# A change to a kernel

A Trainium2 kernel in raw Bass. Each change is traced through the code before it is run; then its result is given, and at the end why.

## The inputs

From the reference program:

~~~python
kernel_name = 'mk_gps_d1_gnn_r8_4f7cbd'
~~~

The reference program's inputs, by name, type and shape:

~~~text
x: float32 [6250, 256]
src: int32 [100000]
dst: int32 [100000]
edge_type_16: int32 [100000]
edge_weight1: float32 [100000, 1]
L0_gnn_weight: float32 [16, 256, 256]
L0_mix_Wqkv: float32 [256, 768]
L0_mix_Wproj: float32 [256, 256]
L0_mix_bproj: float32 [256]
L0_mix_ln_g: float32 [256]
L0_mix_ln_b: float32 [256]
L0_mix_Wg1: float32 [256, 64]
L0_mix_bg1: float32 [64]
L0_mix_Wg2: float32 [64, 256]
L0_mix_bg2: float32 [256]
L0_ffn_router_w: float32 [8, 256]
L0_ffn_w1: float32 [8, 256, 256]
L0_ffn_b1: float32 [8, 256]
L0_ffn_w2: float32 [8, 256, 256]
L0_ffn_b2: float32 [8, 256]
~~~

## The kernel

This version passes the check below. Parts that the changes do not touch are left out, as marked.

~~~python
from contextlib import ExitStack
import concourse.bass as bass
from concourse import mybir
ALU = mybir.AluOpType
ACT = mybir.ActivationFunctionType
AX = mybir.AxisListType
F32 = mybir.dt.float32
F32R = mybir.dt.float32r
I32 = mybir.dt.int32
U32 = mybir.dt.uint32
P = 128
EPS = 1e-5
HI, LO = 0, 1
PASSES = ((HI, HI), (LO, HI), (HI, LO))
class Tally:
    def __init__(self, sem):
        self.sem, self.n = sem, 0
    def inc(self, instruction):
        instruction.then_inc(self.sem, 1)
        self.n = self.n + 1
    def link(self, eng, instruction):
        self.inc(instruction)
        eng.wait_ge(self.sem, self.n)
def gps_layer(nc, x, src, dst, rel, norm, Wr, Wqkv, Wproj, bproj, ln_g, ln_b, Wg1, bg1, Wg2, bg2,
              router_w, w1, b1, w2, b2, out):
    N, C = x.shape
    E = src.shape[0]
    R = Wr.shape[0]
    X = router_w.shape[0]
    G = Wg1.shape[1]
    NT = -(-N // P)
    TAIL = N - (NT - 1) * P
    NP = NT // 2
    CC = C // P
    HEAD = C // 8
    NB = P // HEAD
    EPT = 16
    SUP = 4
    WIN = P
    STEP = 32
    SHIFT = 2
    ET = NT * EPT
    ER = 112
    EB = ET // ER
    PAD_DST = -100000
    VW = P + 1
    KVW = C + CC * VW
    WC = 4
    AHEAD = 2 * X
    FAR = 1 << 19
    SLOTS = 7
    RING = 16
    assert N * 16 == E and NT == 2 * NP + 1 and ET == EB * ER and NT % SLOTS == 0 and CC == 2
    table = nc.dram_tensor("table", [NT * P * R, C], F32).ap()
    kv_d = nc.dram_tensor("kv_d", [NT, P, KVW], F32).ap()
    xt_d = nc.dram_tensor("xt_d", [NT, P, 2 * C], F32).ap()
    hg_d = nc.dram_tensor("hg_d", [NT, G, P], F32).ap()
    dsl_d = nc.dram_tensor("dsl_d", [P, ET], F32).ap()
    gnn_d = nc.dram_tensor("gnn_d", [NT * P, C], F32).ap()
    ctx = ExitStack()
    with ctx:
        def sb(name, shape, dt, where=ctx):
            return where.enter_context(nc.sbuf_tensor(name, shape, dt))
        def sem(name):
            return ctx.enter_context(nc.semaphore(name))
        xres = sb("xres", [P, NT, C], F32)
        wreg = sb("wreg", [P, 2, 4, CC, WC, C], F32R)
        raw = sb("raw", [P, 2, CC * WC * C], F32)
        stg = sb("stg", [P, RING, C], F32)
        wproj = sb("wproj", [P, 2, CC, C], F32R)
        wqc = sb("wqc", [P, 2, CC, C], F32R)
        gidx = sb("gidx", [P, ET], I32)
        dpr = sb("dpr", [P, ET], F32)
        nrm = sb("nrm", [P, ET], F32)
        ident = sb("ident", [P, P], F32)
        ones = sb("ones", [P, P], F32)
# ... lines 77 to 109 left out
        mh = sb("mh", [P, 8, C], F32R, two)
        ml = sb("ml", [P, 8, C], F32R, two)
        sel = sb("sel", [P, 8, P], F32R, two)
# ... lines 113 to 116 left out
        idxcur = sb("idxcur", [P, 2 * EPT], I32, two)
        bank = [ctx.enter_context(nc.psum_tensor(f"bank{b}", [P, 512], F32)) for b in range(8)]
# ... lines 119 to 122 left out
        lo_i = raw[:, 1, 0:ET].bitcast(I32)
# ... lines 124 to 205 left out
        idx_cur = sem("idx_cur")
# ... lines 207 to 209 left out
        sel_done = sem("sel_done")
        edge_mm = sem("edge_mm")
        edge_add = sem("edge_add")
# ... lines 213 to 226 left out
        far_idx, far_dst, far_turn, far_row, far_uniq, far_in, far_msg, far_mm, far_sum, far_st, far_ld, far_x, \
            far_init = (sem("far_" + n) for n in ("idx", "dst", "turn", "row", "uniq", "in", "msg", "mm", "sum", "st",
                                                  "ld", "x", "init"))
        k_shift_diag = sem("k_shift_diag")
        kmb_mm = sem("kmb_mm")
        ctx_done = sem("ctx_done")
        wqc_done = sem("wqc_done")
        block = ctx.enter_context(nc.Block())
        def halves(t):
            return t.bitcast(F32)
        def edge_window(q):
            first = (STEP * q - WIN // 2) % P
            return dbl[:, (P - first) % P:(P - first) % P + P]
        def window_parts(q):
            return {0: [(64, 128, -1), (0, 64, 0)], 1: [(96, 128, -1), (0, 96, 0)],
                    2: [(0, 128, 0)], 3: [(32, 64, 0), (64, 128, 0), (0, 32, 1)]}[q]
        def apart(eng):
            eng.sem_inc(waited[eng_names.index(eng.engine)], 1)
        def first_phase_over(eng):
            eng.wait_ge(gnn_mm, 8 * NT)
            eng.wait_ge(bias_in, NT)
            eng.wait_ge(kmax_up, NT)
            eng.wait_ge(hgt_cp, NT)
            eng.wait_ge(kv_cp, 2 * NT)
            for b, n in ((0, NP + 1), (1, NP)):
                eng.wait_ge(xt_st[b], 16 * n)
                eng.wait_ge(kv_st[b], 16 * n)
                eng.wait_ge(hg_st[b], 16 * n)
        def adds_before(i, s):
            parts = sum(len(window_parts(q % 4)) for q in range(s))
            if isinstance(i, int) and i == 0 and s < 2:
                return s
            return 16 * i + parts - 2
        @block.sync
        def _(sp):
            sp.wait_ge(cleared, 1)
            for a, v in ((src_r, src), (rel_r, rel), (dst_r, dst), (norm_r, norm.rearrange("e a -> (e a)"))):
                a3 = a.rearrange("p (b e) -> p b e", b=EB)
                first = (ER - SHIFT) * P
                sp.dma_start(a3[SHIFT:ER, 0, :], v[0:first].rearrange("(p e) -> p e", e=P)).then_inc(edges_in, 16)
                mid = first + (EB - 2) * ER * P
                sp.dma_start(a3[:, 1:EB - 1, :], v[first:mid].rearrange("(b p e) -> p b e", p=ER, e=P)).then_inc(edges_in, 16)
                full = (E - mid) // P
                sp.dma_start(a3[0:full, EB - 1, :], v[mid:mid + full * P].rearrange("(p e) -> p e", e=P)).then_inc(edges_in, 16)
                sp.dma_start(a3[full:full + 1, EB - 1, 0:E - mid - full * P],
                             v[mid + full * P:E].rearrange("(a e) -> a e", a=1)).then_inc(edges_in, 16)
            sp.wait_ge(cleared, 2)
# ... lines 274 to 307 left out
            def load_slots(i):
                for s in range(SLOTS):
                    if not isinstance(i, int) or i > 0:
                        sp.wait_ge(ctx_mm, SLOTS * (i - 1) + s + 1)
                    sp.dma_start(slot[:, s, :], kv_d[bass.ds(SLOTS * i + s, 1)].rearrange("a p f -> (a p) f")
                                 ).then_inc(kv_in[s], 16)
# ... lines 314 to 317 left out
            def load_pair(p, nt):
                if not isinstance(p, int) or p > 0:
                    sp.wait_ge(proj_mm, p)
                sp.dma_start(halves(xtp[:, 0:nt, :]), xt_d[bass.ds(2 * p, nt)].rearrange("a p f -> p a f")).then_inc(xtp_in, 16)
                sp.dma_start(hgp[:, 0:nt, :], hg_d[bass.ds(2 * p, nt)].rearrange("a p f -> p a f")).then_inc(xtp_in, 16)
            def store_pair(p, nt):
                sp.wait_ge(y_add, 2 * X * p + X * nt + AHEAD)
                if nt == 2:
                    sp.dma_start(out[0:NP * 2 * P].rearrange("(a p) c -> p a c", p=P)[:, bass.ds(2 * p, 2), :],
                                 xres[:, bass.ds(2 * p, 2), :]).then_inc(out_st, 16)
                else:
                    sp.dma_start(out[(NT - 1) * P:N, :], xres[0:TAIL, NT - 1, :]).then_inc(out_st, 16)
            load_pair(0, 2)
            load_pair(1, 2)
# ... lines 332 to 340 left out
        def _(pool):
            pool.memset(ident[:], 0.0).then_inc(consts, 1)
            pool.memset(ones[:], 1.0).then_inc(consts, 1)
            pool.wait_ge(consts, 2)
            pool.affine_select(out=ident[:], in_=ident[:], compare_op=ALU.not_equal, fill=1.0, base=0,
                               pattern=[[-1, P]], channel_multiplier=1).then_inc(consts, 1)
            pool.iota(smallu[:, 0, :].bitcast(I32), pattern=[[1, X]], base=0, channel_multiplier=0).then_inc(consts, 1)
            pool.iota(raw[:, 0, 0:2 * P].bitcast(I32), pattern=[[0, 2], [1, P]], base=0,
                      channel_multiplier=0).then_inc(consts, 1)
            pool.iota(lo_i, pattern=[[STEP, ET // SUP], [0, SUP]], base=-WIN // 2,
                      channel_multiplier=0).then_inc(consts, 1)
            pool.wait_ge(consts, 6)
            pool.tensor_copy(iota8[:], smallu[:, 0, :].bitcast(I32)).then_inc(consts, 1)
            pool.tensor_copy(dbl[:], raw[:, 0, 0:2 * P].bitcast(I32)).then_inc(consts, 1)
            pool.dma_start(bpb[:], bproj.rearrange("(a c) -> a c", a=1).to_broadcast([P, C])).then_inc(bp_in, 16)
            pool.memset(half, -0.5).then_inc(consts, 1)
            pool.wait_ge(consts, 9)
            pool.wait_ge(cleared, 2)
            pool.wait_ge(bp_in, 16)
            pc = Tally(pool_chain)
            def load_x(i):
                pool.dma_start(xres[:, bass.ds(2 * i, 2), :],
                               x[0:NP * 2 * P].rearrange("(a p) c -> p a c", p=P)[:, bass.ds(2 * i, 2), :]
                               ).then_inc(x_in, 16)
            def load_tail():
                pool.dma_start(xres[0:TAIL, NT - 1, :], x[(NT - 1) * P:N, :]).then_inc(x_in, 16)
            def roots(k, i, b):
                pool.wait_ge(var_ready, k + 1)
                if not isinstance(i, int) or i > 0:
                    pool.wait_ge(hg_pre, k - 1)
                apart(pool)
                pc.link(pool, pool.tensor_scalar(ve[:, 0:1], mv[:, b, 1:2], EPS, None, ALU.add))
                pool.tensor_tensor(rstd[:, b:b + 1], ve[:, 0:1], half[:, 0:1], ALU.pow).then_inc(rstd_ready, 1)
                pool.wait_ge(rstd_ready, k + 1)
# ... lines 375 to 381 left out
                pool.tensor_tensor(xres[:, bass.ds(k, 1), :].rearrange("p a c -> p (a c)"),
                                   xres[:, bass.ds(k, 1), :].rearrange("p a c -> p (a c)"), bpb[:],
                                   ALU.add).then_inc(bias_in, 1)
            load_x(0)
            pool.wait_ge(x_in, 16)
# ... lines 387 to 411 left out
            with pool.If(far > 0):
# ... lines 413 to 416 left out
                pool.affine_select(out=f_low, in_=f_low, compare_op=ALU.is_gt, fill=0.0, base=0,
                                   pattern=[[-1, P]], channel_multiplier=1).then_inc(far_init, 1)
                pool.dma_start(f_dsl, dsl_d).then_inc(far_ld, 16)
                with pool.Fori(0, NT) as k:
# ... lines 421 to 423 left out
                with pool.Fori(0, ET) as t:
                    pool.tensor_copy(f_i[:, 0:1], gidx[:, bass.ds(t, 1)]).then_inc(far_idx, 1)
                    pool.wait_ge(far_idx, t + 1)
                    apart(pool)
                    pool.indirect_dma_start(stg[:, 0, :], None, table,
                                            bass.IndirectOffsetOnAxis(ap=f_i[:, 0:1], axis=0),
                                            bounds_check=NT * P * R - 1, oob_is_err=False).then_inc(far_in, 16)
                    pool.wait_ge(far_dst, t + 1)
                    apart(pool)
                    pool.indirect_dma_start(stg[:, 1, :], None, gnn_d,
                                            bass.IndirectOffsetOnAxis(ap=f_i[:, 1:2], axis=0),
                                            bounds_check=NT * P - 1, oob_is_err=False).then_inc(far_in, 16)
                    pool.wait_ge(far_sum, t + 1)
                    apart(pool)
                    pool.indirect_dma_start(gnn_d, bass.IndirectOffsetOnAxis(ap=f_i[:, 2:3], axis=0),
                                            stg[:, 2, :], None,
                                            bounds_check=NT * P - 1, oob_is_err=False).then_inc(far_st, 16)
                    pool.wait_ge(far_st, 16 * t + 16)
                with pool.Fori(0, NT) as k:
                    pool.dma_start(stg[:, 3:4, :], gnn_d.rearrange("(k p) c -> p k c", p=P)[:, bass.ds(k, 1), :]
                                   ).then_inc(far_ld, 16)
                    pool.wait_ge(far_x, k + 1)
            def gathers(i, groups):
                for s in range(groups):
                    if s % 4 == 0:
                        for g in range(4):
                            if not isinstance(i, int) or i > 0:
                                pool.wait_ge(gath[g], 64 * (2 * i - 1 + s // 4))
                        pool.tensor_copy(idxcur[:, s * SUP:(s + 4) * SUP],
                                         gidx[:, bass.ds((8 * i + s) * SUP, 4 * SUP)]).then_inc(idx_cur, 1)
                        pool.wait_ge(idx_cur, 2 * i + s // 4 + 1)
                    if s >= 4 or not isinstance(i, int) or i > 0:
                        pool.wait_ge(msg_lo, SUP * (8 * i + s - 3))
                        apart(pool)
                    for j in range(SUP):
                        pool.indirect_dma_start(
                            stg[:, (s % 4) * SUP + j, :], None, table,
                            bass.IndirectOffsetOnAxis(ap=idxcur[:, s * SUP + j:s * SUP + j + 1], axis=0),
                            bounds_check=NT * P * R - 1, oob_is_err=False).then_inc(gath[s % 4], 16)
                    if s == 0 and not (isinstance(i, int) and i < 2):
                        roots2(i - 2, 2)
            def roots2(p, nt):
                pool.wait_ge(var2_ready, 2 * p + nt)
                apart(pool)
                pc.link(pool, pool.tensor_scalar(ve[:, 0:nt], mv[:, 0:nt, 1], EPS, None, ALU.add))
                pool.tensor_tensor(rstd[:, 0:nt], ve[:, 0:nt], half[:, 0:nt], ALU.pow).then_inc(rstd2_ready, 1)
            gathers(0, 8)
            base = pc.n
            gathers(1, 8)
            with pool.Fori(2, NP) as i:
                pc.n = base + i - 2
                gathers(i, 8)
            pc.n = base + NP - 2
            gathers(NP, 4)
            roots2(NP - 1, 2)
            roots2(NP, 1)
        @block.scalar
        def _(act):
            chunks = [Wr[WC * n:WC * n + WC] for n in range(4)] + \
                     [w[WC * n:WC * n + WC] for w in (w1, w2) for n in range(2)]
            def load_chunk(n):
                for c in range(CC):
                    act.dma_start(raw[:, n % 2, :].rearrange("p (c r o) -> p c r o", c=CC, r=WC)[:, c],
                                  chunks[n].rearrange("r (c p) o -> p c r o", p=P)[:, c]).then_inc(raw_in[n % 2], 16)
            def split_hi(n):
                act.wait_ge(raw_in[n % 2], 32 * (n // 2 + 1))
                act.copy(wreg[:, HI, n % 4].rearrange("p c r o -> p (c r o)"), raw[:, n % 2, :]).then_inc(w_hi, 1)
# ... lines 491 to 495 left out
            act.wait_ge(setup_pe, 3)
            act.copy(nrm[:, 0:4 * ER], bank[4][:, 0:4 * ER]).then_inc(setup_act, 1)
            act.copy(nrm[:, 4 * ER:ET], bank[5][:, 0:ET - 4 * ER]).then_inc(setup_act, 1)
            act.wait_ge(mixw_in, 64)
            act.copy(wkvg[:, HI, :, 0:2 * C], wkv_raw[:]).then_inc(setup_act, 1)
# ... lines 501 to 509 left out
            def table_out(k, j):
                if j % 4 == 0:
                    if not isinstance(k, int) or k > 0:
                        act.wait_ge(tbl_st[j // 4], 16 * k)
                act.wait_ge(gnn_mm, 8 * k + j + 1)
                act.copy(stage[:, j // 4, (j % 4) * 512:(j % 4 + 1) * 512], bank[3 + j % 4][:]).then_inc(tbl_act, 1)
            def xt_high(k, i, b):
                act.wait_ge(xt_psum, k + 1)
                if not isinstance(i, int) or i > 0:
                    act.wait_ge(gnn_mm, 8 * k - 8)
                    act.wait_ge(xt_st[b], 16 * i)
                act.copy(xt[b][:, HI].rearrange("p c n -> p (c n)"), bank[0][:, 0:C]).then_inc(xt_hi, 1)
# ... lines 522 to 555 left out
            def exps(i):
                for s in range(SLOTS):
                    act.wait_ge(k_shift, SLOTS * i + s + 1)
                    act.activation(slot[:, s, 0:C], slot[:, s, 0:C], ACT.Exp).then_inc(k_exp, 1)
            with act.Fori(0, NT // SLOTS) as i:
# ... lines 561 to 564 left out
            def msgs(i, s, first):
                S = 8 * i + s
                act.wait_ge(gath[s % 4], 64 * (2 * i + s // 4 + 1))
                if s >= 2 or not first:
                    act.wait_ge(edge_mm, S - 1)
                for j in range(SUP):
                    act.activation(mh[:, (s % 2) * SUP + j, :], stg[:, (s % 4) * SUP + j, :], ACT.Copy,
                                   scale=nrm[:, bass.ds(SUP * S + j, 1)]).then_inc(msg_hi, 1)
            def cols2(t, n):
                return t.rearrange("p (c n) -> p c n", c=CC)[:, :, 0:n]
            def GATE(p, nt):
                act.wait_ge(gate_mm, p + 1)
                for c in range(CC):
                    act.activation(gate[:, c * 256:c * 256 + nt * P], bank[5][:, c * 256:c * 256 + nt * P], ACT.Tanh,
                                   bias=bg2h[:, c:c + 1], scale=0.5).then_inc(gate_act, 1)
                act.wait_ge(og_dve, p + 1)
                act.copy(og[:, HI, :, 0:nt * P], cols2(ogf, nt * P)).then_inc(og_hi, 1)
            def TURN(p, nt):
                act.wait_ge(tt_mm, p + 1)
                act.copy(tt[:, HI, :, 0:nt * P], cols2(bank[5][:], nt * P)).then_inc(tt_hi, 1)
            def LOGIT(p, nt):
                act.wait_ge(gap_dve, p + 1)
                act.activation(th[:, 0:nt], dlt[:, 0:nt], ACT.Tanh, scale=0.5).then_inc(gap_act, 1)
            def COMBT(p, nt):
                act.wait_ge(ct_mm, p + 1)
                act.copy(ct[:, 0:nt * P], bank[6][0:X, 0:nt * P]).then_inc(ct_act, 1)
            def LAYER1(p, nt, e):
                T = X * p + e
# ... lines 593 to 599 left out
                                   ACT.Gelu, bias=b1c[:, 2 * e + c:2 * e + c + 1]).then_inc(h_act, 1)
                act.wait_ge(h_act, 2 * T + 2)
                if e >= 2:
                    act.wait_ge(y_mm, T - 1)
                act.copy(ht[e % 2][:, HI, :, 0:nt * P], cols2(hf[e % 2], nt * P)).then_inc(h_hi, 1)
            def slot_of(i, s, groups, p1, n1, p2, n2):
                if s < groups:
                    msgs(i, s, isinstance(i, int) and i == 0)
                in_slot(s, p1, n1, p2, n2, GATE=GATE, TURN=TURN, LOGIT=LOGIT, COMBT=COMBT, LAYER1=LAYER1)
            run(act, slot_of, NP)
        @block.vector
        def _(dve):
            ch = Tally(dve_chain)
            dve.sem_inc(y_add, AHEAD)
            dve.memset(src_r, 0)
            dve.memset(rel_r, 0)
            dve.memset(dst_r, PAD_DST)
            dve.memset(norm_r, 0.0).then_inc(cleared, 1)
            dve.memset(vrow[:], 0.0)
            dve.memset(xres[96:P, NT - 1, :], 0.0)
            for b in range(2):
                for c in range(CC):
# ... lines 622 to 625 left out
            ch.inc(dve.scalar_tensor_tensor(out=erow[:, 0, :], in0=src_r, scalar=float(R), in1=rel_r,
                                            op0=ALU.mult, op1=ALU.add))
            ch.inc(dve.tensor_copy(erow[:, 1, :], dst_r))
            dve.wait_ge(setup_pe, 1)
            ch.inc(dve.tensor_copy(gidx[:, 0:4 * ER], bank[0][:, 0:4 * ER]))
            ch.inc(dve.tensor_copy(gidx[:, 4 * ER:ET], bank[1][:, 0:ET - 4 * ER]))
            dve.wait_ge(consts, 8)
            dve.wait_ge(setup_pe, 2)
            ch.inc(dve.tensor_tensor(dpr[:, 0:4 * ER], bank[2][:, 0:4 * ER], lo_i[:, 0:4 * ER], ALU.subtract))
            ch.link(dve, dve.tensor_tensor(dpr[:, 4 * ER:ET], bank[3][:, 0:ET - 4 * ER], lo_i[:, 4 * ER:ET], ALU.subtract))
            ch.link(dve, dve.tensor_scalar(mask, dpr[:], 0.0, None, ALU.is_lt))
            ch.link(dve, dve.scalar_tensor_tensor(out=mask, in0=dpr[:], scalar=PAD_DST / 2.0, in1=mask,
                                                  op0=ALU.is_gt, op1=ALU.mult))
# ... lines 639 to 667 left out
            def split_lo(n):
                dve.wait_ge(w_hi, n + 1)
                dve.tensor_tensor(wreg[:, LO, n % 4].rearrange("p c r o -> p (c r o)"), raw[:, n % 2, :],
                                  halves(wreg[:, HI, n % 4].rearrange("p c r o -> p (c r o)")),
                                  ALU.subtract).then_inc(w_lo, 1)
# ... lines 673 to 688 left out
            def table_out(k, j):
                if j % 4 == 1:
                    if not isinstance(k, int) or k > 0:
                        dve.wait_ge(tbl_st[j // 4], 16 * k)
                dve.wait_ge(gnn_mm, 8 * k + j + 1)
                dve.tensor_copy(stage[:, j // 4, (j % 4) * 512:(j % 4 + 1) * 512], bank[3 + j % 4][:]).then_inc(tbl_dve, 1)
            def xt_low(k, b):
                dve.wait_ge(xt_hi, k + 1)
                dve.tensor_tensor(xt[b][:, LO].rearrange("p c n -> p (c n)"), bank[0][:, 0:C],
                                  halves(xt[b][:, HI].rearrange("p c n -> p (c n)")), ALU.subtract).then_inc(xt_lo, 1)
            def tile_dve(k, i, b, rows, nxt):
# ... lines 700 to 703 left out
                dve.scalar_tensor_tensor(out=hgn[:, 0, :], in0=bank[2][:, 0:G], scalar=s2[:, b:b + 1], in1=g1b[:],
                                         op0=ALU.mult, op1=ALU.add).then_inc(hg_pre, 1)
                if nxt:
                    layer_norm(*nxt)
# ... lines 708 to 738 left out
            def shifts(i):
                for s in range(SLOTS):
                    dve.wait_ge(kv_in[s], 16 * i + 16)
                    dve.tensor_tensor(slot[:, s, 0:C], slot[:, s, 0:C], kmb[:], ALU.subtract).then_inc(k_shift, 1)
# ... lines 743 to 760 left out
            with dve.If(far > 0):
# ... lines 762 to 764 left out
                with dve.Fori(0, ET) as t:
# ... lines 766 to 768 left out
                    dve.tensor_copy(f_i[:, 1:2], dcol).then_inc(far_dst, 1)
                    dve.tensor_scalar(f_turn, ones[:], dcol, None, ALU.mult).then_inc(far_turn, 1)
                    dve.wait_ge(far_row, t + 1)
                    fch.link(dve, dve.tensor_scalar(f_same, bank[6][:, 0:P], dcol, None, ALU.is_equal))
                    fch.link(dve, dve.tensor_tensor(f_turn, f_same, f_low, ALU.mult))
                    fch.link(dve, dve.tensor_reduce(f_dup, f_turn, AX.X, ALU.add))
                    dve.scalar_tensor_tensor(out=f_i[:, 2:3], in0=f_dup, scalar=float(FAR), in1=dcol,
                                             op0=ALU.mult, op1=ALU.add).then_inc(far_uniq, 1)
                    dve.wait_ge(far_in, 32 * t + 32)
                    dve.tensor_scalar(stg[:, 3, :], stg[:, 0, :], nrm[:, bass.ds(t, 1)], None,
                                      ALU.mult).then_inc(far_msg, 1)
                    dve.wait_ge(far_mm, t + 1)
                    dve.wait_ge(far_uniq, t + 1)
                    dve.tensor_tensor(stg[:, 2, :], bank[7][:, 0:C], stg[:, 1, :], ALU.add).then_inc(far_sum, 1)
                with dve.Fori(0, NT) as k:
                    dve.wait_ge(far_ld, 16 * k + 16 * (NT + 2))
                    xk = xres[:, bass.ds(k, 1), :]
                    dve.tensor_tensor(xk, xk, stg[:, 3:4, :], ALU.add).then_inc(far_x, 1)
            with dve.Else():
                dve.sem_inc(dve_chain, 3 * ET)
            ch.n = ch.n + 3 * ET
            def msgs(i, s, first):
                S = 8 * i + s
                if s >= 2 or not first:
                    dve.wait_ge(edge_mm, S - 1)
                for j in range(SUP):
                    dve.tensor_scalar(sel[:, (s % 2) * SUP + j, :], edge_window(s % 4), dpr[:, bass.ds(SUP * S + j, 1)],
                                      None, ALU.is_equal).then_inc(sel_done, 1)
                for j in range(SUP):
                    m = (s % 2) * SUP + j
                    dve.wait_ge(msg_hi, SUP * S + j + 1)
                    dve.scalar_tensor_tensor(out=ml[:, m, :], in0=stg[:, (s % 4) * SUP + j, :],
                                             scalar=nrm[:, bass.ds(SUP * S + j, 1)], in1=halves(mh[:, m, :]),
                                             op0=ALU.mult, op1=ALU.subtract).then_inc(msg_lo, 1)
            def adds(i, s):
                dve.wait_ge(edge_mm, 8 * i + s + 1)
                if not (isinstance(i, int) and i == 0 and s == 0):
                    dve.wait_ge(edge_add, adds_before(i, s))
                for a, b, t in window_parts(s % 4):
                    if isinstance(i, int) and not 0 <= 2 * i + s // 4 + t < NT:
                        continue
                    k = 2 * i + s // 4 + t
                    xk = xres[a:b, bass.ds(k, 1), :].rearrange("p a c -> p (a c)")
                    dve.tensor_tensor(xk, bank[s % 2][a:b, 0:C], xk, ALU.add).then_inc(edge_add, 1)
            def cols2(t, n):
                return t.rearrange("p (c n) -> p c n", c=CC)[:, :, 0:n]
            def GATE(p, nt):
                n = nt * P
                dve.wait_ge(gate_act, 2 * p + 2)
                dve.wait_ge(out_mm, p + 1)
                dve.scalar_tensor_tensor(out=cols2(ogf, n), in0=cols2(gate, n), scalar=1.0,
                                         in1=cols2(bank[4][:], n), op0=ALU.add, op1=ALU.mult).then_inc(og_dve, 1)
            def GATE_LOW(p, nt):
                dve.wait_ge(og_hi, p + 1)
                dve.tensor_tensor(og[:, LO, :, 0:nt * P], cols2(ogf, nt * P),
                                  halves(og[:, HI, :, 0:nt * P]), ALU.subtract).then_inc(og_lo, 1)
            def STATS(p, nt):
                xp = xres[:, bass.ds(2 * p, nt), :]
                dve.wait_ge(proj_mm, p + 1)
                ch.link(dve, dve.tensor_tensor(xp, bank[4][:].rearrange("p (a c) -> p a c", a=2)[:, 0:nt], xp, ALU.add))
                apart(dve)
                for a in range(nt):
                    ch.inc(dve.bn_stats(stats[:, a, :], xres[:, bass.ds(2 * p + a, 1), :].rearrange("p a c -> p (a c)")))
                dve.wait_ge(dve_chain, ch.n)
                apart(dve)
                for a in range(nt):
                    dve.bn_aggr(mv[:, a, :], stats[:, a, :]).then_inc(var2_ready, 1)
            def NORM(p, nt):
                dve.wait_ge(rstd2_ready, p + 1)
                for a in range(nt):
                    dve.tensor_scalar(tn[:, a, :], xres[:, bass.ds(2 * p + a, 1), :].rearrange("p a c -> p (a c)"),
                                      mv[:, a, 0:1], rstd[:, a:a + 1], ALU.subtract, ALU.mult).then_inc(tn_dve, 1)
            def TURN_LOW(p, nt):
                dve.wait_ge(tt_hi, p + 1)
                dve.tensor_tensor(tt[:, LO, :, 0:nt * P], cols2(bank[5][:], nt * P),
                                  halves(tt[:, HI, :, 0:nt * P]), ALU.subtract).then_inc(tt_lo, 1)
            def LOGIT(p, nt):
                dve.wait_ge(logit_mm, p + 1)
                ch.link(dve, dve.tensor_copy(lg[:, 0:nt], bank[4][:, 0:nt * X].rearrange("p (a e) -> p a e", a=nt)))
                apart(dve)
                for a in range(nt):
                    ch.inc(dve.max(top[:, a, :], lg[:, a, :]))
                dve.wait_ge(dve_chain, ch.n)
                apart(dve)
                dve.tensor_tensor(dlt[:, 0:nt], top[:, 0:nt, 0], top[:, 0:nt, 1], ALU.subtract).then_inc(gap_dve, 1)
                for a in range(nt):
                    ch.inc(dve.max_index(smallu[:, a, :], top[:, a, :], lg[:, a, :]))
            def COMB(p, nt):
# ... lines 857 to 866 left out
                dve.wait_ge(y_add, 2 * X * p + AHEAD)
                dve.tensor_tensor(comb[:, 0:nt], cb2[:, 0:nt], lg[:, 0:nt], ALU.add).then_inc(comb_dve, 1)
                xp = xres[:, bass.ds(2 * p, nt), :]
                dve.tensor_tensor(xp, xp, tn[:, 0:nt], ALU.add).then_inc(acc_dve, 1)
            def BIAS2(p, nt):
                dve.wait_ge(b2_mm, p + 1)
                dve.wait_ge(acc_dve, p + 1)
                xp = xres[:, bass.ds(2 * p, nt), :]
                dve.tensor_tensor(xp, bank[7][:].rearrange("p (a c) -> p a c", a=2)[:, 0:nt], xp,
                                  ALU.add).then_inc(b2_add, 1)
            def LOW(p, nt, e):
                n = nt * P
                dve.wait_ge(h_hi, X * p + e + 1)
                dve.tensor_tensor(ht[e % 2][:, LO, :, 0:n], cols2(hf[e % 2], n),
                                  halves(ht[e % 2][:, HI, :, 0:n]), ALU.subtract).then_inc(h_lo, 1)
            def ADD(p, nt, e):
                dve.wait_ge(y_mm, X * p + e + 1)
                if e == 0:
                    dve.wait_ge(b2_add, p + 1)
                else:
                    dve.wait_ge(y_add, 2 * X * p + nt * e + AHEAD)
                for a in range(nt):
                    xk = xres[:, bass.ds(2 * p + a, 1), :].rearrange("p a c -> p (a c)")
                    dve.scalar_tensor_tensor(out=xk, in0=bank[6 + e % 2][:, a * C:(a + 1) * C],
                                             scalar=comb[:, a, e:e + 1], in1=xk, op0=ALU.mult,
                                             op1=ALU.add).then_inc(y_add, 1)
            def slot_of(i, s, groups, p1, n1, p2, n2):
                if not isinstance(i, int) and s == 0:
                    ch.n = ch.base + CHAIN2 * (i - 2)
                if s < groups:
                    msgs(i, s, isinstance(i, int) and i == 0)
                if s == 0 and not (isinstance(i, int) and i == 0):
                    if groups:
                        adds(i - 1, 7)
                elif 0 < s <= groups:
                    adds(i, s - 1)
                in_slot(s, p1, n1, p2, n2, GATE=GATE, GATE_LOW=GATE_LOW, STATS=STATS, NORM=NORM, TURN_LOW=TURN_LOW,
                        LOGIT=LOGIT, COMB=COMB, BIAS2=BIAS2, LOW=LOW, ADD=ADD)
            def before_loop():
                ch.base = ch.n
            def after_loop():
                ch.n = ch.base + CHAIN2 * (NP - 2)
            run(dve, slot_of, NP, before_loop, after_loop)
        @block.tensor
        def _(pe):
            pe.wait_ge(consts, 8)
            for a, (rows, at, need) in enumerate(((erow[:, 0, :], 0, 1), (erow[:, 1, :], 2, 2), (norm_r, 4, 2))):
                pe.wait_ge(dve_chain, need)
                for j in range(EB):
                    mm = pe.transpose(bank[at + j // 4][:, (j % 4) * ER:(j % 4 + 1) * ER],
                                      rows[:, j * P:(j + 1) * P], ident[0:ER, 0:ER])
                mm.then_inc(setup_pe, 1)
            pe.wait_ge(mixw_in, 64)
# ... lines 920 to 931 left out
            for c in range(CC):
                pe.matmul(bank[5][:, 0:G], lnbb[:, c, :], wg1_raw[:, c, :], start=(c == 0), stop=False)
            pe.matmul(bank[5][:, 0:G], ones[0:1, :], bg1r, start=False, stop=True)
            pe.matmul(bank[5][0:1, G:G + 1], cnt, ones[:, 0:1], start=True, stop=True).then_inc(setup_pe, 1)
            def three(dst, stat, mov, k0=0, chunks=CC):
                n = 0
                for c in range(chunks):
                    for a, b in PASSES:
                        mm = pe.matmul(dst, stat(a, c), mov(b, c), start=(n == 0), stop=(n == 3 * chunks - 1))
                        n += 1
                return mm
            def turn(k, b):
                pe.wait_ge(xn_ready, k + 1)
                if not isinstance(k, int) or k > 0:
                    pe.wait_ge(xt_lo, k)
                for c in range(CC):
                    mm = pe.transpose(bank[0][:, c * P:(c + 1) * P], xn[b][:, c * P:(c + 1) * P], ident[:])
                mm.then_inc(xt_psum, 1)
            def relations(k, b, j):
                if j % 2 == 0:
                    if j >= 4 or not isinstance(k, int) or k > 0:
                        pe.wait_ge(tbl_act, 4 * k + j // 2 - 1)
                else:
                    if j >= 4 or not isinstance(k, int) or k > 0:
                        pe.wait_ge(tbl_dve, 4 * k + (j - 3) // 2)
                w = 2 * (j % 2)
                three(bank[3 + j % 4][:], lambda a, c: xt[b][:, a, c, :],
                      lambda h, c: wreg[:, h, j // 2, c, w:w + 2, :].rearrange("p r o -> p (r o)")).then_inc(gnn_mm, 1)
# ... lines 960 to 984 left out
            with pe.Fori(1, NP) as i:
                tile_pe(2 * i, i, 0, (2 * i + 1, 1))
                tile_pe(2 * i + 1, i, 1, (2 * i + 2, 0))
            tile_pe(NT - 1, NP, 0, None)
            pe.wait_ge(kmax_up, NT)
            for c in range(CC):
# ... lines 991 to 993 left out
            pe.matmul(bank[1][:, 0:C], ones[:], dg[:], start=True, stop=True).then_inc(kmb_mm, 1)
            def contexts(i, first, last):
                for s in range(SLOTS):
                    pe.wait_ge(k_exp, SLOTS * i + s + 1)
                    rows = TAIL if last and s == SLOTS - 1 else P
                    for c in range(CC):
                        mm = pe.matmul(bank[2 + c][:, 0:VW], slot[0:rows, s, c * P:(c + 1) * P],
                                       slot[0:rows, s, C + c * VW:C + (c + 1) * VW],
                                       start=(first and s == 0), stop=(last and s == SLOTS - 1))
                    mm.then_inc(ctx_mm, 1)
            contexts(0, True, False)
            with pe.Fori(1, NT // SLOTS - 1) as i:
                contexts(i, False, False)
            contexts(NT // SLOTS - 1, False, True)
            pe.wait_ge(ctx_done, CC * NB)
            for d in range(CC):
                for c in range(CC):
                    mm = pe.matmul(bank[4][:, d * C + c * P:d * C + (c + 1) * P], wqt[:, c, d * P:(d + 1) * P],
                                   ctxbd[:, c, :], start=True, stop=True)
            mm.then_inc(setup_pe, 1)
            def edges(i, s, first):
                S = 8 * i + s
                if s >= 2 or not first:
                    pe.wait_ge(edge_add, adds_before(i, s - 1) if s >= 1 else adds_before(i - 1, 7))
                pe.wait_ge(sel_done, SUP * S + SUP)
                for j in range(SUP):
                    m = (s % 2) * SUP + j
                    pe.wait_ge(msg_lo, SUP * S + j + 1)
                    pe.matmul(bank[s % 2][:, 0:C], sel[:, m, :], mh[:, m, :], start=(j == 0), stop=False)
                    mm = pe.matmul(bank[s % 2][:, 0:C], sel[:, m, :], ml[:, m, :], start=False, stop=(j == SUP - 1))
                mm.then_inc(edge_mm, 1)
            def OUT(p, nt):
                n = nt * P
                pe.wait_ge(xtp_in, 32 * p + 32)
                if not isinstance(p, int) or p > 0:
                    pe.wait_ge(gap_dve, p)
                    pe.wait_ge(tt_lo, p)
                for v in range(CC):
                    mm = three(bank[4][:, v * 256:v * 256 + n], lambda a, c: wqc[:, a, c, v * P:(v + 1) * P],
                               lambda h, c: xtp[:, 0:nt, h * C + c * P:h * C + (c + 1) * P])
                mm.then_inc(out_mm, 1)
                for v in range(CC):
                    mm = pe.matmul(bank[5][:, v * 256:v * 256 + n], wg2[:, v * P:(v + 1) * P],
                                   hgp[:, 0:nt, :].rearrange("p a n -> p (a n)"), start=True, stop=True)
                mm.then_inc(gate_mm, 1)
            def PROJ(p, nt):
                pe.wait_ge(og_lo, p + 1)
                for a in range(nt):
                    mm = three(bank[4][:, a * C:(a + 1) * C], lambda h, c: og[:, h, c, a * P:(a + 1) * P],
                               lambda h, c: wproj[:, h, c, :])
                mm.then_inc(proj_mm, 1)
            def TURN(p, nt):
                pe.wait_ge(tn_dve, 2 * p + nt)
                for a in range(nt):
                    for c in range(CC):
                        mm = pe.transpose(bank[5][:, c * 256 + a * P:c * 256 + (a + 1) * P],
                                          tn[:, a, c * P:(c + 1) * P], ident[:])
                mm.then_inc(tt_mm, 1)
            def LOGIT(p, nt):
                pe.wait_ge(tt_lo, p + 1)
                for a in range(nt):
                    for m in range(2 * CC):
                        h, c = m // CC, m % CC
                        mm = pe.matmul(bank[4][:, a * X:(a + 1) * X], halves(tt[:, h, c, a * P:(a + 1) * P]),
                                       rwt[:, c, :], start=(m == 0), stop=(m == 2 * CC - 1))
                mm.then_inc(logit_mm, 1)
            def COMBT(p, nt):
                pe.wait_ge(comb_dve, p + 1)
                for a in range(nt):
                    mm = pe.transpose(bank[6][0:X, a * P:(a + 1) * P], comb[:, a, :], ident[:])
                mm.then_inc(ct_mm, 1)
            def BIAS2(p, nt):
                pe.wait_ge(ct_act, p + 1)
                for a in range(nt):
                    mm = pe.matmul(bank[7][:, a * C:(a + 1) * C], ct[:, a * P:(a + 1) * P], b2s[:],
                                   start=True, stop=True)
                mm.then_inc(b2_mm, 1)
            def LAYER1(p, nt, e):
                n = nt * P
                if e == 0:
                    pe.wait_ge(y_add, 2 * X * p + AHEAD)
                    pe.wait_ge(tt_lo, p + 1)
                else:
                    if e >= 2:
                        pe.wait_ge(h_act, 2 * (X * p + e) - 2)
# ... lines 1079 to 1083 left out
            def LAYER2(p, nt, e):
                pe.wait_ge(h_lo, X * p + e + 1)
                if e >= 2:
                    pe.wait_ge(y_add, 2 * X * p + nt * (e - 1) + AHEAD)
                elif e == 1:
                    pe.wait_ge(b2_add, p + 1)
                for a in range(nt):
                    mm = three(bank[6 + e % 2][:, a * C:(a + 1) * C], lambda h, c: ht[e % 2][:, h, c, a * P:(a + 1) * P],
                               lambda h, c: wreg[:, h, 2 + e // WC, c, e % WC, :])
                mm.then_inc(y_mm, 1)
            def slot_of(i, s, groups, p1, n1, p2, n2):
                in_slot(s, p1, n1, p2, n2, OUT=OUT, PROJ=PROJ, TURN=TURN, LOGIT=LOGIT, COMBT=COMBT, BIAS2=BIAS2,
                        LAYER1=LAYER1, LAYER2=LAYER2)
                if s < groups:
                    edges(i, s, isinstance(i, int) and i == 0)
            pe.wait_ge(dve_chain, FLAG_READY)
            far = pe.value_load(flag[0:1, 0:1], min_val=0, max_val=NT * P * R)
            with pe.If(far > 0):
                with pe.Fori(0, ET) as t:
                    pe.wait_ge(far_turn, t + 1)
                    pe.transpose(bank[6][:, 0:P], f_turn, ident[:]).then_inc(far_row, 1)
                    pe.wait_ge(far_msg, t + 1)
                    pe.matmul(bank[7][:, 0:C], f_same, stg[:, 3, :], start=True, stop=True).then_inc(far_mm, 1)
            pe.wait_ge(wqc_done, 1)
            run(pe, slot_of, NP)
EDGE_PREP = 13
WG1_READY = EDGE_PREP + 7
FLAG_READY = WG1_READY + 2
MIXW_READY = FLAG_READY + 3
CHAIN2 = 15
SLOTS_OF_PAIR = (
    ("-COMB", "-LAYER1 0", "-COMBT", "-LOW 0", "-LAYER1 1", "-BIAS2", "-LOW 1"),
    ("-LAYER2 0", "-LAYER1 2", "+OUT", "-ADD 0", "-LOW 2"),
    ("-LAYER2 1", "-LAYER1 3", "+GATE", "-LAYER2 2", "-ADD 1", "+GATE_LOW", "-LOW 3"),
# ... lines 1118 to 1120 left out
    ("+TURN", "-LAYER2 7", "+TURN_LOW", "-ADD 7"),
    ("+LOGIT",),
)
def in_slot(s, p1, n1, p2, n2, **steps):
    for entry in SLOTS_OF_PAIR[s]:
        name, *expert = entry[1:].split()
        p, nt = (p1, n1) if entry[0] == "+" else (p2, n2)
        if nt and name in steps:
            steps[name](p, nt, *map(int, expert))
def run(eng, slot_of, pairs, before_loop=None, after_loop=None):
    for s in range(8):
        slot_of(0, s, 8, None, 0, None, 0)
    for s in range(8):
        slot_of(1, s, 8, 0, 2, None, 0)
    if before_loop:
        before_loop()
    with eng.Fori(2, pairs) as i:
        for s in range(8):
            slot_of(i, s, 8, i - 1, 2, i - 2, 2)
    if after_loop:
        after_loop()
    for s in range(8):
        slot_of(pairs, s, 4, pairs - 1, 2, pairs - 2, 2)
    for s in range(8):
        slot_of(pairs + 1, s, 0, pairs, 1, pairs - 1, 2)
    for s in range(8):
        slot_of(pairs + 2, s, 0, None, 0, pairs, 1)
_INS = ['x', 'src', 'dst', 'edge_type_16', 'edge_weight1', 'L0_gnn_weight', 'L0_mix_Wqkv', 'L0_mix_Wproj',
        'L0_mix_bproj', 'L0_mix_ln_g', 'L0_mix_ln_b', 'L0_mix_Wg1', 'L0_mix_bg1', 'L0_mix_Wg2', 'L0_mix_bg2',
        'L0_ffn_router_w', 'L0_ffn_w1', 'L0_ffn_b1', 'L0_ffn_w2', 'L0_ffn_b2']
def kernel(**inputs):
    import numpy as _np
    import concourse.bacc as _bacc
    from concourse import mybir as _mybir
    from concourse.bass_utils import run_bass_kernel_spmd as _run
    nc = _bacc.Bacc("TRN2", target_bir_lowering=False, num_devices=1, dynamic_dma_scratch_size=8192)
    arrays, args = {}, []
    for name in _INS:
        a = _np.ascontiguousarray(inputs[name])
        arrays[f"in_{name}"] = a
        args.append(nc.dram_tensor(f"in_{name}", a.shape, _mybir.dt.from_np(a.dtype), kind="ExternalInput").ap())
    args.append(nc.dram_tensor("out_x", inputs["x"].shape, _mybir.dt.float32, kind="ExternalOutput").ap())
    gps_layer(nc, *args)
    r = _run(nc, [arrays], core_ids=[0])
    return r.results[0]["out_x"]
~~~

## The check

Each version is built for the chip and then run in the instruction-level simulator with its race detector on. The run must end, and the outputs must be finite and agree with the reference within bounds. A version can fail by a data race, a semaphore race, a deadlock, NaN or inf, wrong values, a read of memory that it has not written, or a refusal by the build. The simulator fills memory that was never written with NaN and refuses most reads of bytes that still belong to an earlier tile.

## Change 1, to the kernel above

~~~diff
--- before.py
+++ after.py
@@ -37,11 +37,12 @@
     EPT = 16
     SUP = 4
     WIN = P
-    STEP = 32
-    SHIFT = 2
-    ET = NT * EPT
-    ER = 112
-    EB = ET // ER
+    STEP = 64
+    SHIFT = 4
+    TAIL_GROUPS = EPT // SUP + 1
+    ER = 99
+    EB = 8
+    ET = ER * EB
     PAD_DST = -100000
     VW = P + 1
     KVW = C + CC * VW
@@ -50,7 +51,8 @@
     FAR = 1 << 19
     SLOTS = 7
     RING = 16
-    assert N * 16 == E and NT == 2 * NP + 1 and ET == EB * ER and NT % SLOTS == 0 and CC == 2
+    assert N * EPT == E and NT == 2 * NP + 1 and NT % SLOTS == 0 and CC == 2
+    assert -(-E // P) + SHIFT <= (8 * NP + TAIL_GROUPS) * SUP <= ET and 4 * EB * P == RING * C
     table = nc.dram_tensor("table", [NT * P * R, C], F32).ap()
     kv_d = nc.dram_tensor("kv_d", [NT, P, KVW], F32).ap()
     xt_d = nc.dram_tensor("xt_d", [NT, P, 2 * C], F32).ap()
@@ -238,8 +240,7 @@
             first = (STEP * q - WIN // 2) % P
             return dbl[:, (P - first) % P:(P - first) % P + P]
         def window_parts(q):
-            return {0: [(64, 128, -1), (0, 64, 0)], 1: [(96, 128, -1), (0, 96, 0)],
-                    2: [(0, 128, 0)], 3: [(32, 64, 0), (64, 128, 0), (0, 32, 1)]}[q]
+            return [(0, 128, 0)] if q else [(64, 128, -1), (0, 64, 0)]
         def apart(eng):
             eng.sem_inc(waited[eng_names.index(eng.engine)], 1)
         def first_phase_over(eng):
@@ -252,11 +253,8 @@
                 eng.wait_ge(xt_st[b], 16 * n)
                 eng.wait_ge(kv_st[b], 16 * n)
                 eng.wait_ge(hg_st[b], 16 * n)
-        def adds_before(i, s):
-            parts = sum(len(window_parts(q % 4)) for q in range(s))
-            if isinstance(i, int) and i == 0 and s < 2:
-                return s
-            return 16 * i + parts - 2
+        def adds_before(i, u):
+            return 6 * i + 3 * (u // 2) + 2 * (u % 2) - 1
         @block.sync
         def _(sp):
             sp.wait_ge(cleared, 1)
@@ -347,7 +345,7 @@
             pool.iota(smallu[:, 0, :].bitcast(I32), pattern=[[1, X]], base=0, channel_multiplier=0).then_inc(consts, 1)
             pool.iota(raw[:, 0, 0:2 * P].bitcast(I32), pattern=[[0, 2], [1, P]], base=0,
                       channel_multiplier=0).then_inc(consts, 1)
-            pool.iota(lo_i, pattern=[[STEP, ET // SUP], [0, SUP]], base=-WIN // 2,
+            pool.iota(lo_i, pattern=[[STEP, ET // (2 * SUP)], [0, 2 * SUP]], base=-WIN // 2,
                       channel_multiplier=0).then_inc(consts, 1)
             pool.wait_ge(consts, 6)
             pool.tensor_copy(iota8[:], smallu[:, 0, :].bitcast(I32)).then_inc(consts, 1)
@@ -449,8 +447,9 @@
                         for g in range(4):
                             if not isinstance(i, int) or i > 0:
                                 pool.wait_ge(gath[g], 64 * (2 * i - 1 + s // 4))
-                        pool.tensor_copy(idxcur[:, s * SUP:(s + 4) * SUP],
-                                         gidx[:, bass.ds((8 * i + s) * SUP, 4 * SUP)]).then_inc(idx_cur, 1)
+                        n = min(4, groups - s) * SUP
+                        pool.tensor_copy(idxcur[:, s * SUP:s * SUP + n],
+                                         gidx[:, bass.ds((8 * i + s) * SUP, n)]).then_inc(idx_cur, 1)
                         pool.wait_ge(idx_cur, 2 * i + s // 4 + 1)
                     if s >= 4 or not isinstance(i, int) or i > 0:
                         pool.wait_ge(msg_lo, SUP * (8 * i + s - 3))
@@ -474,7 +473,7 @@
                 pc.n = base + i - 2
                 gathers(i, 8)
             pc.n = base + NP - 2
-            gathers(NP, 4)
+            gathers(NP, TAIL_GROUPS)
             roots2(NP - 1, 2)
             roots2(NP, 1)
         @block.scalar
@@ -606,7 +605,7 @@
                 if s < groups:
                     msgs(i, s, isinstance(i, int) and i == 0)
                 in_slot(s, p1, n1, p2, n2, GATE=GATE, TURN=TURN, LOGIT=LOGIT, COMBT=COMBT, LAYER1=LAYER1)
-            run(act, slot_of, NP)
+            run(act, slot_of, NP, TAIL_GROUPS)
         @block.vector
         def _(dve):
             ch = Tally(dve_chain)
@@ -791,25 +790,25 @@
                 S = 8 * i + s
                 if s >= 2 or not first:
                     dve.wait_ge(edge_mm, S - 1)
-                for j in range(SUP):
-                    dve.tensor_scalar(sel[:, (s % 2) * SUP + j, :], edge_window(s % 4), dpr[:, bass.ds(SUP * S + j, 1)],
-                                      None, ALU.is_equal).then_inc(sel_done, 1)
+                dve.tensor_tensor(sel[:, (s % 2) * SUP:(s % 2 + 1) * SUP, :],
+                                  edge_window(s // 2 % 2).unsqueeze(1).to_broadcast([P, SUP, P]),
+                                  dpr[:, bass.ds(SUP * S, SUP)].unsqueeze(2).to_broadcast([P, SUP, P]),
+                                  ALU.is_equal).then_inc(sel_done, 1)
                 for j in range(SUP):
                     m = (s % 2) * SUP + j
                     dve.wait_ge(msg_hi, SUP * S + j + 1)
                     dve.scalar_tensor_tensor(out=ml[:, m, :], in0=stg[:, (s % 4) * SUP + j, :],
                                              scalar=nrm[:, bass.ds(SUP * S + j, 1)], in1=halves(mh[:, m, :]),
                                              op0=ALU.mult, op1=ALU.subtract).then_inc(msg_lo, 1)
-            def adds(i, s):
-                dve.wait_ge(edge_mm, 8 * i + s + 1)
-                if not (isinstance(i, int) and i == 0 and s == 0):
-                    dve.wait_ge(edge_add, adds_before(i, s))
-                for a, b, t in window_parts(s % 4):
-                    if isinstance(i, int) and not 0 <= 2 * i + s // 4 + t < NT:
+            def adds(i, u):
+                dve.wait_ge(edge_mm, 8 * i + min(2 * u + 2, TAIL_GROUPS if isinstance(i, int) and i == NP else 8))
+                if not (isinstance(i, int) and i == 0 and u == 0):
+                    dve.wait_ge(edge_add, adds_before(i, u))
+                for a, b, t in window_parts(u % 2):
+                    if isinstance(i, int) and not 0 <= 2 * i + u // 2 + t < NT:
                         continue
-                    k = 2 * i + s // 4 + t
-                    xk = xres[a:b, bass.ds(k, 1), :].rearrange("p a c -> p (a c)")
-                    dve.tensor_tensor(xk, bank[s % 2][a:b, 0:C], xk, ALU.add).then_inc(edge_add, 1)
+                    xk = xres[a:b, bass.ds(2 * i + u // 2 + t, 1), :].rearrange("p a c -> p (a c)")
+                    dve.tensor_tensor(xk, bank[u % 2][a:b, 0:C], xk, ALU.add).then_inc(edge_add, 1)
             def cols2(t, n):
                 return t.rearrange("p (c n) -> p c n", c=CC)[:, :, 0:n]
             def GATE(p, nt):
@@ -895,18 +894,17 @@
                     ch.n = ch.base + CHAIN2 * (i - 2)
                 if s < groups:
                     msgs(i, s, isinstance(i, int) and i == 0)
-                if s == 0 and not (isinstance(i, int) and i == 0):
-                    if groups:
-                        adds(i - 1, 7)
-                elif 0 < s <= groups:
-                    adds(i, s - 1)
+                if s == 0 and groups and not (isinstance(i, int) and i == 0):
+                    adds(i - 1, 3)
+                elif s % 2 == 0 and 0 < s <= groups or s == groups:
+                    adds(i, (s - 1) // 2)
                 in_slot(s, p1, n1, p2, n2, GATE=GATE, GATE_LOW=GATE_LOW, STATS=STATS, NORM=NORM, TURN_LOW=TURN_LOW,
                         LOGIT=LOGIT, COMB=COMB, BIAS2=BIAS2, LOW=LOW, ADD=ADD)
             def before_loop():
                 ch.base = ch.n
             def after_loop():
                 ch.n = ch.base + CHAIN2 * (NP - 2)
-            run(dve, slot_of, NP, before_loop, after_loop)
+            run(dve, slot_of, NP, TAIL_GROUPS, before_loop, after_loop)
         @block.tensor
         def _(pe):
             pe.wait_ge(consts, 8)
@@ -1011,16 +1009,18 @@
                     mm = pe.matmul(bank[4][:, d * C + c * P:d * C + (c + 1) * P], wqt[:, c, d * P:(d + 1) * P],
                                    ctxbd[:, c, :], start=True, stop=True)
             mm.then_inc(setup_pe, 1)
-            def edges(i, s, first):
+            def edges(i, s, groups, first):
                 S = 8 * i + s
-                if s >= 2 or not first:
-                    pe.wait_ge(edge_add, adds_before(i, s - 1) if s >= 1 else adds_before(i - 1, 7))
-                pe.wait_ge(sel_done, SUP * S + SUP)
+                u = s // 2
+                if s % 2 == 0 and (u >= 2 or not first):
+                    pe.wait_ge(edge_add, adds_before(i, u - 1) if u else adds_before(i - 1, 3))
+                pe.wait_ge(sel_done, S + 1)
                 for j in range(SUP):
                     m = (s % 2) * SUP + j
                     pe.wait_ge(msg_lo, SUP * S + j + 1)
-                    pe.matmul(bank[s % 2][:, 0:C], sel[:, m, :], mh[:, m, :], start=(j == 0), stop=False)
-                    mm = pe.matmul(bank[s % 2][:, 0:C], sel[:, m, :], ml[:, m, :], start=False, stop=(j == SUP - 1))
+                    pe.matmul(bank[u % 2][:, 0:C], sel[:, m, :], mh[:, m, :], start=(s % 2 == 0 and j == 0), stop=False)
+                    mm = pe.matmul(bank[u % 2][:, 0:C], sel[:, m, :], ml[:, m, :], start=False,
+                                   stop=(j == SUP - 1 and (s % 2 == 1 or s == groups - 1)))
                 mm.then_inc(edge_mm, 1)
             def OUT(p, nt):
                 n = nt * P
@@ -1095,7 +1095,7 @@
                 in_slot(s, p1, n1, p2, n2, OUT=OUT, PROJ=PROJ, TURN=TURN, LOGIT=LOGIT, COMBT=COMBT, BIAS2=BIAS2,
                         LAYER1=LAYER1, LAYER2=LAYER2)
                 if s < groups:
-                    edges(i, s, isinstance(i, int) and i == 0)
+                    edges(i, s, groups, isinstance(i, int) and i == 0)
             pe.wait_ge(dve_chain, FLAG_READY)
             far = pe.value_load(flag[0:1, 0:1], min_val=0, max_val=NT * P * R)
             with pe.If(far > 0):
@@ -1105,7 +1105,7 @@
                     pe.wait_ge(far_msg, t + 1)
                     pe.matmul(bank[7][:, 0:C], f_same, stg[:, 3, :], start=True, stop=True).then_inc(far_mm, 1)
             pe.wait_ge(wqc_done, 1)
-            run(pe, slot_of, NP)
+            run(pe, slot_of, NP, TAIL_GROUPS)
 EDGE_PREP = 13
 WG1_READY = EDGE_PREP + 7
 FLAG_READY = WG1_READY + 2
@@ -1127,7 +1127,7 @@
         p, nt = (p1, n1) if entry[0] == "+" else (p2, n2)
         if nt and name in steps:
             steps[name](p, nt, *map(int, expert))
-def run(eng, slot_of, pairs, before_loop=None, after_loop=None):
+def run(eng, slot_of, pairs, tail_groups, before_loop=None, after_loop=None):
     for s in range(8):
         slot_of(0, s, 8, None, 0, None, 0)
     for s in range(8):
@@ -1140,7 +1140,7 @@
     if after_loop:
         after_loop()
     for s in range(8):
-        slot_of(pairs, s, 4, pairs - 1, 2, pairs - 2, 2)
+        slot_of(pairs, s, tail_groups, pairs - 1, 2, pairs - 2, 2)
     for s in range(8):
         slot_of(pairs + 1, s, 0, pairs, 1, pairs - 1, 2)
     for s in range(8):
~~~

### Trace

1. Hunks in order.
- Constants: STEP 64, SHIFT 4, TAIL_GROUPS = 16//4+1 = 5, ER 99, EB 8, ET 792; two asserts.
- `window_parts` and `adds_before` now go by pairs of groups (u = s//2).
- The `lo_i` iota has pattern [[64, ET//8],[0,8]].
- `gathers` copies n columns into `idxcur`; the tail call becomes `gathers(NP, TAIL_GROUPS)`.
- ACT, DVE and PE call `run` with TAIL_GROUPS.
- DVE `msgs`: one broadcast `tensor_tensor` fills four `sel` slots and increments `sel_done` once.
- DVE `adds(i, u)`: banks 0/1 by u%2, semaphores `edge_mm` and `edge_add`.
- DVE `slot_of`: new conditions for calling `adds`.
- PE `edges`: accumulates a pair in bank[u%2]; new waits on `edge_add` and `sel_done`.
- `run`: the iteration at `pairs` has `tail_groups` instead of 4.

2. Sizes. The old asserts need ET = NT*16 = EB*112, NT odd and a multiple of 7. The new assert `(8 * NP + TAIL_GROUPS) * SUP <= ET` with ET = 792 gives 8*NP+5 <= 198, so NP <= 24. With NP = 24, NT = 49: (192+5)*4 = 788 <= 792. The lower bound is at most 784+4 = 788, which holds. 4*8*128 = 4096 = 16*256 holds if C = 256, as CC == 2 implies. NT = 49 is used below; it is an inference from the sizes, and the finding must not depend on it.

3. Setup transposes. Eight chunks of 99 rows: four per bank, 4*99 = 396 columns, within 512. The second bank's copy takes 792-396 = 396. These are legal. The iota yields 99*8 = 792 entries, matching `raw[:, 1, 0:ET]`. The views `src_r`, `erow` and others are defined in left-out lines, so their exact fit is not decided here.

4. Do the window and the row mapping agree? Pair u covers columns 8u..8u+7 and, with SHIFT 4, average nodes 64u-32..64u+31. Its window is 64u-64..64u+63. For u even, `first` = 64 and the slice is `dbl[:, 64:192]`, so row m matches offset (m+64)%128, as a window starting at 64 mod 128 requires. For u odd the slice is 0:128. `window_parts(0)` puts rows 64..127 in tile -1 and rows 0..63 in tile 0; for u = 2, k = 2i+1-1 = 2i and 2i+1. All agree. Edges outside the window have the far branch, whose loops over the edge columns use ET in the printed lines.

5. The new `sel` write: inputs `dbl` and `dpr` broadcast to [P,4,P], both in SBUF from partition 0, so they start in one quadrant. `sel_done` reaches S+1 after group S, which is what `pe.wait_ge(sel_done, S + 1)` asks. Slot reuse is guarded by `dve.wait_ge(edge_mm, S - 1)`. No mismatch.

6. Accumulation. In pair u, group 2u starts with `start=(s % 2 == 0 and j == 0)`, and group 2u+1 continues in the same bank. The PSUM page of the Trainium skill says the first matmul clears the bank's written bits and the rest accumulate, which suits one group per bank. The other pair uses the other bank. In the tail, s = 4 is alone and stops by `s == groups - 1`.

7. `adds_before`. Adds per i: 2, 1, 2, 1, with one skipped at (0,0) since k = -1. The value is 1 at (0,1), 2 at (0,2), 4 at (0,3), 5 at (1,0): all match the increments. PE at (i,u) waits for pairs through u-2; DVE issues adds(u-2) at slot 2u-2, before msgs of slot 2u. No cycle there.

8. Pool tail: at i = 24, s = 4, n = 4, copying `idxcur[:, 16:20]` after `gath[g]` >= 64*48, which covers the earlier gathers from those columns. The ACT wait for s = 4 is gath[0] >= 64*50, and Pool supplies it. Closed.

9. Where does DVE call `adds`? Take groups = 8: slot 0 calls adds(i-1,3) for i > 0; slots 2, 4, 6 call adds(i,0), (i,1), (i,2). Tail, i = NP, groups = 5: slot 0 gives adds(NP-1,3), slot 2 u=0, slot 4 u=1, slot 5 by `s == groups` gives (5-1)//2 = 2. Complete up to here.

10. The remaining iterations: `slot_of(pairs + 1, s, 0, pairs, 1, pairs - 1, 2)` has groups = 0. At s = 0 the test `if s == 0 and groups and not (...)` is false because groups is 0. Control reaches `elif s % 2 == 0 and 0 < s <= groups or s == groups:`. `and` binds tighter, so this is (false) or (0 == 0), true. The old form kept `if groups:` nested under `s == 0`, so its `elif` was never tried there. The call is `adds(NP + 1, (0 - 1) // 2)`, that is u = -1.

11. Inside that call: `dve.wait_ge(edge_mm, 8 * i + min(2 * u + 2, ...))`. i is not NP, so the bound is 8; min(0, 8) = 0, and the wait is for 8*(NP+1) = 8*NP+8. With NP = 24 it is 200. Who increments `edge_mm`? Only PE `edges`, once per group, under `if s < groups`: 8 per i for i = 0..NP-1, then 5, total 8*NP+5 = 197. PE in iterations NP+1 and NP+2 has groups = 0 and adds none. So 200 is never reached, whatever NP is.

12. The next wait in the call is `edge_add` >= 6*25 + 3*(-1) + 2*1 - 1 = 148, against a total of 6*24-1+2+1+1 = 147; unreachable too. The loop over `window_parts(1)` has k = 50-1 = 49, not below NT, so it is skipped; no out-of-range access is built. Only the waits are emitted, so nothing here obliges the build to object.

13. Who is then stuck? DVE stops at the head of iteration NP+1, before COMB, ADD and the later steps of the last pairs. `store_pair` on SP waits for `y_add`, which only DVE raises, and PE and ACT wait on DVE's semaphores. The run cannot end.

14. One other place: adds are now issued at slots 2, 4, 6, so fewer `edge_add` waits lie between the add to tile 2p+1 at slot 2 and STATS on the same rows. STATS itself waits on `proj_mm`. Its slot is in left-out lines of SLOTS_OF_PAIR, so whether an `edge_add` wait lies between cannot be decided.

15. Weighing: windows, counts, banks and gathers agree; the possible ordering gap of step 14 is undecided. The wait for 8*NP+8 on a semaphore that ends at 8*NP+5 is certain on every schedule. The forecast is a hang of the vector engine after the tail groups, and with it of the whole run.

Verdict before the run: it deadlocks (chance of passing: 3 in 100).

### Result

The version deadlocked.

~~~text
DeadlockException: Deadlock detected!
simulate(): machine quiescent with 44 timeline(s) still parked — deadlock:
  core 0 I-1194: parked on SemWait { wait: SyncWait { sync_type: semaphore, id: 130, ant_name: Some("var2_ready"), wait_mode: sem_ge_imm, wait_value: Some(49), wait_reg: None }, receive_overhead_ns: 8 }
  core 0 I-2064: parked on SemWait { wait: SyncWait { sync_type: semaphore, id: 184, ant_name: Some("ct_mm"), wait_mode: sem_ge_imm, wait_value: Some(24), wait_reg: None }, receive_overhead_ns: 8 }
  core 0 I-344: parked on SemWait { wait: SyncWait { sync_type: semaphore, id: 193, ant_name: Some("y_add"), wait_mode: sem_ge_imm, wait_value: Some(400), wait_reg: None }, receive_overhead_ns: 0 }
  core 0 I-3554: parked on SemWait { wait: SyncWait { sync_type: semaphore, id: 165, ant_name: Some("edge_mm"), wait_mode: sem_ge_imm, wait_value: Some(200), wait_reg: None }, receive_overhead_ns: 11 }
  core 0 I-5459: parked on SemWait { wait: SyncWait { sync_type: semaphore, id: 182, ant_name: Some("comb_dve"), wait_mode: sem_ge_imm, wait_value: Some(24), wait_reg: None }, receive_overhead_ns: 29 }
[cut]
~~~

## Trying a fix

Step 10 names the fault, step 11 its arithmetic: I-3554 waits for `edge_mm` at 200, and that count ends at 197. The other printed waits starve behind it. The repair must demand `0 < s` in both arms of the `elif`. No other printed condition slips this way.

~~~diff
--- before.py
+++ after.py
@@ -897,5 +897,5 @@
                 if s == 0 and groups and not (isinstance(i, int) and i == 0):
                     adds(i - 1, 3)
-                elif s % 2 == 0 and 0 < s <= groups or s == groups:
+                elif 0 < s <= groups and (s % 2 == 0 or s == groups):
                     adds(i, (s - 1) // 2)
                 in_slot(s, p1, n1, p2, n2, GATE=GATE, GATE_LOW=GATE_LOW, STATS=STATS, NORM=NORM, TURN_LOW=TURN_LOW,
~~~

With groups = 0 the condition is never true, so no add is emitted after the tail. Slots 2, 4 and 6, and 2, 4 and 5 of the tail, keep theirs. Before STATS reads the sums, GATE_LOW follows the adds on the vector engine and `og_lo` and `proj_mm` lead back to it, which likely orders them. A race or wrong values in the last pairs, hidden so far by the hang, remain the risk; it looks small. Chance of passing: 88 in 100.

The patched version passed the check.

The pass confirms that the hang came from the extra call, and that neither the finished run nor its race check met another fault; the patched version was not run on a chip. The patch cures the fault and gives up nothing of the change: the adds after the paired groups stay. The cause's "must demand `0 < s` in both arms" is too strong: `groups and s == groups` as the second arm would do. No other printed place needs mending.

## Why change 1 failed

The rule is that a wait needs enough increments; it follows from the code. A chip would hang too, since the Trainium skill's page on debugging hangs lists unsatisfiable semaphore waits as a cause (not run). Before the change, `if groups:` stood nested under the `s == 0` branch and the `elif` tested `0 < s <= groups`, so the drain iterations added nothing.

The trace in hindsight. The forecast was right, by the real cause; steps 10 and 11 decided it. Step 12's 148 against 147 recounts: 143 through i = 23, then 2 + 1 + 1.

Two slips. Step 14 says "adds are now issued at slots 2, 4, 6"; slot 0 also issues `adds(i - 1, 3)`, and slot 5 of the tail has an add too, as step 9 had it. Step 13 says that PE and ACT wait on DVE's semaphores. PE does, on `comb_dve` at 24, but ACT is parked on `ct_mm` at 24, which PE raises, so it starves behind DVE only through PE.

The result confirms step 2's inference: `ct_mm` 24 and `var2_ready` 49 = 2*24 + 1 fit NP = 24, NT = 49. The buffer fit in step 3 and the slot of STATS in step 14 rest on left-out lines. The patched version keeps those lines, and its check reported no race; that settles nothing about a chip.

To carry over. When a loop step's guard is regrouped with `and` and `or`, evaluate it for every group count the driver passes, including 0 in drain iterations, and compare each emitted wait with the total increments of its semaphore.
